# A change to a kernel

A Trainium2 kernel in raw Bass. Each change is traced through the code before it is run; then its result is given, and at the end why.

## The inputs

From the reference program:

~~~python
kernel_name = 'mk_rec_standalone_d1_rec_r8_c9d8d2'
_drawn_inputs = setup_inputs
def setup_inputs(seed: int=0):
    np.random.seed(seed)
    _w = jnp.asarray
    def _rec_inputs():
        import jax
        import jax.numpy as jnp
        _rk = jax.random.key(seed)
        r_x = -0.0002422 + 0.999987 * jax.random.normal(jax.random.fold_in(_rk, 1), (2048, 50, 32), jnp.float32)
        return r_x
    r_x = _rec_inputs()
    def _L0_rec_setup():
        import jax, jax.numpy as jnp
        import numpy as np
        B, N, D, T, HOPS = (2048, 50, 32, 2, 1)
        key = jax.random.key(seed)
        ks = jax.random.split(key, 12)
        s = 0.05
        return {'x': jax.random.normal(ks[0], (B, N, D), jnp.float32), 'masker_param': jax.random.normal(ks[1], (T, N * D, N * N), jnp.float32) * s, 'masker_bias': jax.random.normal(ks[2], (T, N * N), jnp.float32) * s, 'weight': jax.random.normal(ks[3], (HOPS, D, D), jnp.float32) * s, 'w_ih': jax.random.normal(ks[4], (3 * D, D), jnp.float32) * s, 'w_hh': jax.random.normal(ks[5], (3 * D, D), jnp.float32) * s, 'b_ih': jax.random.normal(ks[6], (3 * D,), jnp.float32) * s, 'b_hh': jax.random.normal(ks[7], (3 * D,), jnp.float32) * s, 'bn_gamma': jnp.ones((T * N * D,), jnp.float32), 'bn_beta': jnp.zeros((T * N * D,), jnp.float32), 'ln_gamma': jnp.ones((T, N, D), jnp.float32), 'ln_beta': jnp.zeros((T, N, D), jnp.float32), 'attn_w': jax.random.normal(ks[8], (1, D), jnp.float32) * s, 'attn_b': jax.random.normal(ks[9], (1,), jnp.float32) * s}
    _L0_rec_all = _L0_rec_setup()
    _L0_rec_in = {k: v for k, v in _L0_rec_all.items() if k in ('masker_param', 'masker_bias', 'weight', 'w_ih', 'w_hh', 'b_ih', 'b_hh', 'bn_gamma', 'bn_beta', 'ln_gamma', 'ln_beta', 'attn_w', 'attn_b')}
    del _L0_rec_all
    return {'r_x': r_x, 'L0_rec_masker_param': _L0_rec_in['masker_param'], 'L0_rec_masker_bias': _L0_rec_in['masker_bias'], 'L0_rec_weight': _L0_rec_in['weight'], 'L0_rec_w_ih': _L0_rec_in['w_ih'], 'L0_rec_w_hh': _L0_rec_in['w_hh'], 'L0_rec_b_ih': _L0_rec_in['b_ih'], 'L0_rec_b_hh': _L0_rec_in['b_hh'], 'L0_rec_bn_gamma': _L0_rec_in['bn_gamma'], 'L0_rec_bn_beta': _L0_rec_in['bn_beta'], 'L0_rec_ln_gamma': _L0_rec_in['ln_gamma'], 'L0_rec_ln_beta': _L0_rec_in['ln_beta'], 'L0_rec_attn_w': _L0_rec_in['attn_w'], 'L0_rec_attn_b': _L0_rec_in['attn_b']}
def setup_inputs(seed=0):
    import zlib
    import numpy as np
    out = dict(_drawn_inputs(seed))
    spreads = {'L0_rec_bn_gamma': (1.0, 0.2),
     'L0_rec_bn_beta': (0.0, 0.1),
     'L0_rec_ln_gamma': (1.0, 0.2),
     'L0_rec_ln_beta': (0.0, 0.1)}
    factors = {'L0_rec_masker_param': 4.958,
     'L0_rec_masker_bias': 8.0,
     'L0_rec_b_ih': 5.531,
     'L0_rec_b_hh': 5.806}
    for name, (base, spread) in spreads.items():
        noise = np.random.default_rng([zlib.crc32(name.encode()), seed]).standard_normal(out[name].shape)
        drawn = base * np.exp(spread * noise) if base else spread * noise
        out[name] = jnp.asarray(drawn.astype(out[name].dtype))
    for name, factor in factors.items():
        out[name] = (out[name] * factor).astype(out[name].dtype)
    return out
~~~

## The kernel

This version passes the check below. Parts that the changes do not touch are left out, as marked.

~~~python
import concourse.bass as bass
from concourse import mybir
from contextlib import ExitStack
fp32 = mybir.dt.float32
fp32r = mybir.dt.float32r
ALU = mybir.AluOpType
ACT = mybir.ActivationFunctionType
AX = mybir.AxisListType
B, N, D, T = 2048, 50, 32, 2
TN = T * N
P = 128
TILES = B // P
KX = N * D
KF = KX // P
KR = KX - KF * P
# ... lines 16 to 19 left out
GN = 10
# ... lines 21 to 26 left out
SH = P // 2
# ... lines 28 to 36 left out
BANK = 512
QB = 4
ROUNDS = 32 // QB
RC = QB * TN
XPARTS = 4
# ... lines 42 to 48 stand in the diff
F = TN * D
CB = 4
CW = CB * P
QC = (FC + 3) // 4
QR = FQ * QC
PR_BUFS = 6
def wait(eng, sem, value):
    if not (isinstance(value, int) and value <= 0):
        eng.wait_ge(sem, value)
def stage1(nc, psum, xT, W, adjT, ident_d):
    with ExitStack() as ctx:
        sb = lambda name, shape, dt=fp32: ctx.enter_context(nc.sbuf_tensor(name, shape, dt))
        sem = lambda name: ctx.enter_context(nc.semaphore(name))
# ... lines 62 to 70 left out
        rows = sb("rows", [P, 3, GN])
# ... lines 72 to 86 left out
        def _(sp):
            def load_x(bt, half):
                if bt >= 1:
                    sp.wait_ge(x_ready, 2 * bt - 1 + half)
                k0, k1 = XHALVES[half]
                sp.dma_start(x_raw[:, k0:k1, :], xT[bt, :, k0:k1, :]).then_inc(x_loaded[half], 16)
            def load_w(i, group, after):
                if after is not None:
                    sp.wait_ge(w_ready, after)
                sp.dma_start(w_raw[:, 2 * i:2 * i + 2, :], W[group, i] if isinstance(group, int) else
                             W[bass.ds(group, 1), i].rearrange("g p k n -> p (g k) n")).then_inc(w_loaded[i], 16)
            def store_tile(c, c2, tile, group):
                sp.wait_ge(at_ready, c + 1)
# ... lines 100 to 107 left out
            sp.dma_start(ident[:, :], ident_d).then_inc(ident_loaded, 16)
# ... lines 109 to 131 left out
            sp.wait_ge(at_stored[0], 32 * (ITERS * BLK // 2))
            sp.wait_ge(at_stored[1], 32 * (ITERS * BLK // 2))
# ... lines 134 to 144 left out
        def split_x_lo(dve, bt, half):
# ... lines 146 to 148 left out
            last = nc.vector.tensor_tensor(x_lo[:, k0:k1, cols], x_raw[:, k0:k1, :], x_hi[:, k0:k1, cols].bitcast(fp32),
                                           ALU.subtract)
            if half:
                last = nc.vector.tensor_tensor(x_lo[KR:P, KF, cols], x_raw[KR:P, KF, :], x_lo[KR:P, KF, cols].bitcast(fp32),
                                               ALU.subtract)
            last.then_inc(x_ready, 1)
# ... lines 155 to 165 left out
        def split_w_lo(dve, i, it):
            dve.wait_ge(w_hi_ready, it * NU + i + 1)
            k0, k1 = UNITS[i]
            if i < NU - 1:
                nc.vector.tensor_tensor(w_lo[:, k0:k1, :], w_raw[:, k0:k1, :],
                                        w_hi[:, k0:k1, :].bitcast(fp32), ALU.subtract).then_inc(w_ready, 1)
            else:
                nc.vector.tensor_tensor(w_lo[0:BIAS_HI, KF, :], w_raw[0:BIAS_HI, KC, :],
                                        w_lo[0:BIAS_HI, KF, :].bitcast(fp32), ALU.subtract).then_inc(w_ready, 1)
# ... lines 175 to 221 left out
        def _(dve):
            nc.vector.memset(an[:].rearrange("p c q h m -> p (c q h m)"), 0.0).then_inc(pad_zeroed, 1)
            dve.wait_ge(pad_zeroed, 1)
            def normalise(c, c2, start=False):
                dve.wait_ge(u_ready, c + 1)
                nc.vector.tensor_reduce(rows[:, 0], u[:, c2], AX.X, ALU.add).then_inc(dve_step, 1)
                dve.wait_ge(dve_step, 3 * c + 1)
                nc.vector.tensor_scalar_add(rows[:, 1], rows[:, 0], EPS_ROW).then_inc(dve_step, 1)
                dve.wait_ge(dve_step, 3 * c + 2)
                nc.vector.reciprocal(rows[:, 2], rows[:, 1]).then_inc(dve_step, 1)
# ... lines 232 to 234 left out
                nc.vector.tensor_tensor(an[:, c2, :, :, 0:N].rearrange("p q h m -> p h q m"),
                                        u[:, c2].rearrange("p (h q) m -> p h q m", h=2),
                                        rows[:, 2].rearrange("p (h q) -> p h q", h=2).unsqueeze(3).to_broadcast([P, 2, PAIRS, N]),
                                        ALU.mult).then_inc(an_ready, 1)
# ... lines 239 to 264 left out
        def _(pe):
            def transposes(c, c2, start=False):
# ... lines 267 to 269 left out
                for q in range(PAIRS):
                    last = nc.tensor.transpose(tr_out(c2)[:, q * P:(q + 1) * P],
                                               an[:, c2, q].rearrange("p h m -> p (h m)"), ident[:, :])
                last.then_inc(tr_done, 1)
            def window(it, w, blk, c, start=False, bank_free=False, none_before=False):
# ... lines 275 to 278 left out
                for i, (k0, k1) in enumerate(UNITS):
# ... lines 280 to 283 left out
                    for k in range(k0, k1):
# ... lines 285 to 288 left out
                        for n, (a, b, r) in enumerate(products):
                            last = nc.tensor.matmul(mm_out(w % 2), a[0:r, k, cols], b[0:r, k, :],
                                                    start=k == 0 and n == 0, stop=k == KF and n == 1)
                    if i == NU - 1:
                        last.then_inc(mm_done, 1)
                    elif w == BLK - 1:
                        last.then_inc(w_used, 1)
# ... lines 296 to 319 left out
def stage2(nc, psum, ins, adjT, hF, stats):
    with ExitStack() as ctx:
        sb = lambda name, shape, dt=fp32: ctx.enter_context(nc.sbuf_tensor(name, shape, dt))
        sem = lambda name: ctx.enter_context(nc.semaphore(name))
        adj = sb("adj_sb", [2 * N, 2, TN, SH])
        xs = sb("xs_sb", [2 * N, 2, SH, 2 * D])
        xg = sb("xg_sb", [P, 2, ROUNDS, N * QB])
        xg_hi = sb("xg_hi", [P, 2, ROUNDS, N * QB], fp32r)
        xg_lo = sb("xg_lo", [P, 2, ROUNDS, N * QB], fp32r)
        hG = sb("hG", [P, 2, TN, 32])
        hT = sb("hT", [P, TN, D])
        hC = sb("hC", [P, FC, P])
        ident = sb("ident2_sb", [P, P])
        m_hi = sb("m_hi", [P, 2, RC], fp32r)
# ... lines 334 to 341 stand in the diff
        biases = sb("biases_sb", [P, 2, 3])
        bias = sb("bias", [P, 3])
# ... lines 344 to 350 stand in the diff
        adj_loaded = [sem("adj_loaded0"), sem("adj_loaded1")]
        xg_loaded = [sem("xg_loaded0"), sem("xg_loaded1")]
        xg_hi_ready, xg_ready = sem("xg_hi_ready"), sem("xg_ready")
        ax_done, m_hi_ready, m_ready = sem("ax_done"), sem("m_hi_ready"), sem("m_ready")
        gate_done = [sem(f"{g}_done") for g in ("r", "z", "n")]
        r_ready, z_ready, n_in_ready, n_ready = sem("r_ready"), sem("z_ready"), sem("n_in_ready"), sem("n_ready")
        d_step, h_ready = sem("d_step"), sem("h_ready")
# ... lines 358 to 365 stand in the diff
            bank = {R_G: 2, Z_G: 3 + s % 2, N_G: 5 + s % 2}[gate]
            return psum[:, bank * BANK:bank * BANK + RC]
        turn_bank = psum[:, 7 * BANK:8 * BANK]
        batches = [(c, min(c + 4, FC)) for c in range(0, FC, 4)]
        assert len(batches) == ROUNDS - 1
        block = ctx.enter_context(nc.Block())
        @block.sync
        def _(sp):
            def load_adj(tile, r):
                sp.dma_start(adj[:, r], adjT[tile].rearrange("h m c s -> (h m) c s")).then_inc(adj_loaded[r], 16)
                sp.dma_start(xs[:, r], ins["xz"][tile]).then_inc(adj_loaded[r], 16)
            def load_xg(tile, r):
                sp.dma_start(xg[:, r], ins["xg"][tile]).then_inc(xg_loaded[r], 16)
            def iteration(it, more):
                for r in range(2):
                    tile = it * 2 + r
                    if more:
                        sp.wait_ge(ax_done, (tile + 1) * ROUNDS)
                        load_adj(tile + 2, r)
                    sp.wait_ge(h_ready, (tile + 1) * ROUNDS)
                    if more:
                        load_xg(tile + 2, r)
            for dst, src in ((wT4, "wT4"), (wih, "wihT"), (whh4, "whhT4"), (biases, "biases")):
                sp.dma_start(dst[:], ins[src]).then_inc(consts_loaded, 16)
            load_xg(0, 0)
            load_adj(0, 0)
            sp.dma_start(ident[:], ins["ident"]).then_inc(ident_loaded, 16)
# ... lines 393 to 398 left out
            for n in range(len(batches)):
                sp.wait_ge(hC_stored[n], 16 * TILES)
        @block.scalar
        def _(act):
# ... lines 403 to 405 left out
            def x_hi(it, r, k):
                if k == 0:
                    act.wait_ge(xg_loaded[r], (it + 1) * 16)
                    wait(act, gate_done[Z_G], it * S if r else it * S - ROUNDS)
                g = slice(k * XG, (k + 1) * XG)
                nc.scalar.copy(xg_hi[:, r, g], xg[:, r, g]).then_inc(xg_hi_ready, 1)
            def m_halves(it, s):
                act.wait_ge(ax_done, it * S + s + 1)
                nc.scalar.copy(m_hi[:, s % 2], ax_bank(s)).then_inc(m_hi_ready, 1)
            def evacuate(tile, n):
                act.wait_ge(turned, tile * len(batches) + n + 1)
                wait(act, hC_stored[n], 16 * tile)
                c0, c1 = batches[n]
                nc.scalar.copy(hC[:, c0:c1, :].rearrange("p c b -> p (c b)"),
                               turn_bank[:, 0:(c1 - c0) * P]).then_inc(hC_ready, 1)
            def store(tile, n):
                act.wait_ge(hC_ready, tile * len(batches) + n + 1)
                c0, c1 = batches[n]
                nc.scalar.dma_start(hF[tile, :, c0:c1, :], hC[:, c0:c1, :]).then_inc(hC_stored[n], 16)
            def turn(it, more):
                for s in range(S):
                    r, q = divmod(s, ROUNDS)
                    if q and (r or not (isinstance(it, int) and it == 0)):
                        evacuate(it * 2 + r - 1, q - 1)
                    if s + 1 < S or more:
                        wait(act, gate_done[Z_G], it * S + s)
# ... lines 432 to 438 left out
                    wait(act, n_in_ready, it * S + s)
# ... lines 440 to 457 left out
        def _(dve):
# ... lines 459 to 462 left out
            for j in range(4):
                q = slice(D * j, D * j + D)
                nc.vector.tensor_copy(wd[q, 0, :, q], psum[q, 0:3 * D].rearrange("p (g e) -> p g e", g=3))
                last = nc.vector.tensor_copy(wd[q, 1, :, q], whh4[q, :].rearrange("p (g e) -> p g e", g=3))
            last.then_inc(blocks_ready, 1)
            nc.vector.tensor_tensor(bias[:], biases[:, 0], biases[:, 1], ALU.add).then_inc(bias_ready, 1)
            dve.wait_ge(wd_hi_ready, 1)
            nc.vector.tensor_tensor(wd_lo[:], wd[:], wd_hi[:].bitcast(fp32), ALU.subtract).then_inc(wd_ready, 1)
            dve.wait_ge(bias_ready, 1)
            def m_halves(it, s):
                dve.wait_ge(m_hi_ready, it * S + s + 1)
                nc.vector.tensor_tensor(m_lo[:, s % 2], ax_bank(s), m_hi[:, s % 2].bitcast(fp32),
                                        ALU.subtract).then_inc(m_ready, 1)
            def by_masker(ap):
                return ap.rearrange("p (t c) -> p t c", t=T)
            def update(it, s):
                dve.wait_ge(gate_done[N_G], it * S + s + 1)
                dve.wait_ge(r_ready, it * S + s + 1)
                nc.vector.scalar_tensor_tensor(out=n_in[:, s % 2], in0=gate_bank(N_G, s), scalar=bias[:, N_G:N_G + 1],
                                               in1=r_gate[:], op0=ALU.add, op1=ALU.mult).then_inc(n_in_ready, 1)
            def finish(it, s):
# ... lines 484 to 487 left out
                x_b = xg[:, r, q].unsqueeze(1).to_broadcast([P, T, N * QB])
                nc.vector.tensor_tensor(by_masker(diff), x_b, by_masker(n_gate), ALU.subtract).then_inc(d_step, 1)
                dve.wait_ge(d_step, base + 1)
                dve.wait_ge(z_ready, it * S + s + 1)
                nc.vector.tensor_tensor(diff, diff, z_gate, ALU.mult).then_inc(d_step, 1)
# ... lines 493 to 498 stand in the diff
                    dve.wait_ge(h_ready, (tile + 1) * ROUNDS)
                    wait(dve, turned, tile * len(batches))
                c = slice(k * TC, (k + 1) * TC)
                nc.vector.transpose(hT[:, c], hG[:, r, c]).then_inc(hT_ready, 1)
            def turn(it, more):
                for s in range(S):
# ... lines 505 to 512 stand in the diff
                        turn_rows(it, r, 0)
                    elif q < TPARTS - 1 and r:
                        turn_rows(it, 0, q + 1)
                    elif q < TPARTS - 1 and not (isinstance(it, int) and it == 0):
                        turn_rows(it - 1, 1, q + 1)
            m_halves(0, 0)
            turn(0, True)
            with dve.Fori(1, TILES // 2 - 1) as it:
                turn(it, True)
# ... lines 522 to 568 stand in the diff
                    g = slice(k * XG, (k + 1) * XG)
                    TT(xg_lo[:, r, g], xg[:, r, g], xg_hi[:, r, g].bitcast(fp32), ALU.subtract).then_inc(xg_ready, 1)
# ... lines 571 to 582 stand in the diff
            nc.tensor.matmul(psum[:, 0:3 * D], wT4[:], wih[:], start=True, stop=True).then_inc(g_product, 1)
            pe.wait_ge(wd_ready, 1)
            def aggregate(s):
                r, q = divmod(s, ROUNDS)
                out_ = ax_bank(s).rearrange("p (c g) -> p c g", g=QB)
                for gi in range(QB):
                    for i in range(2):
                        b = 32 * i + q * QB + gi
                        last = nc.tensor.matmul(out_[SH * i:SH * i + SH, :, gi], xs[:, r, b, :], adj[:, r, :, b], start=True, stop=True)
                last.then_inc(ax_done, 1)
            def gates(it, s, more):
# ... lines 594 to 602 left out
                for gate in (R_G, N_G, Z_G):
                    if gate == Z_G:
                        if q and (r or not (isinstance(it, int) and it == 0)):
                            turn_chunks(it * 2 + r - 1, q - 1)
                        wait(pe, h_ready, it * S + s - 1)
                    elif gate == N_G:
                        wait(pe, h_ready, it * S + s - 1)
                    else:
                        wait(pe, r_ready, it * S + s)
                    terms = []
                    for part, (hi, lo) in enumerate(((m_hi[:, s % 2], m_lo[:, s % 2]), xb)):
                        terms += [(wd_lo[:, part, gate], hi), (wd_hi[:, part, gate], lo), (wd_hi[:, part, gate], hi)]
                    for i, (w, m) in enumerate(terms):
                        last = nc.tensor.matmul(gate_bank(gate, s), w, m, start=i == 0, stop=i == len(terms) - 1)
                    last.then_inc(gate_done[gate], 1)
            def turn_chunks(tile, n):
# ... lines 619 to 624 stand in the diff
                                               features[:, c * P:(c + 1) * P], ident[:])
                last.then_inc(turned, 1)
            def turn(it, more):
# ... lines 628 to 635 left out
            with pe.Fori(1, TILES // 2 - 1) as it:
                turn(it, True)
            turn(TILES // 2 - 1, False)
            for n in range(len(batches)):
                turn_chunks(TILES - 1, n)
def stage3(nc, psum, ins, hF, stats, out):
# ... lines 642 to 651 stand in the diff
        square_mask = sb("square_mask_sb", [P, D])
        pool_mask = sb("pool_mask_sb", [P, FC + 1, D])
        spread = sb("spread_sb", [TN, FC, P], fp32r)
        fold_out = sb("fold_out_sb", [P, T * D])
        par = sb("par_sb", [P, 4, FC])
        aw = sb("awF_sb", [P, 1])
        ab = sb("abF_sb", [P, 1])
        rowpar = sb("rowpar_sb", [TN, 3, D])
# ... lines 660 to 667 stand in the diff
        sums = sb("sums_sb", [P, 2])
        c0 = sb("c0_sb", [P, 1])
        csum = sb("csum_sb", [P, 1])
# ... lines 671 to 674 left out
        spread_raw = h[0:TN, 1].rearrange("p c b -> p (c b)")[:, 0:FC * P]
        sq = sb("sq3", [P, 3, CW])
        sqp = sb("sqp3", [P, 3, CW])
# ... lines 678 to 684 stand in the diff
        w = sb("w3", [P, 3, CB, TN])
        wT = sb("wT3", [TN, 3, CW])
        w_hi = sb("w_hi3", [TN, CW], fp32r)
        w_lo = sb("w_lo3", [TN, CW], fp32r)
# ... lines 689 to 697 stand in the diff
        qs_ready, qt_done, qt_read = sem("qs_ready"), sem("qt_done"), sem("qt_read")
        var_ready, rstd_ready, shifted, exp_ready, w_ready = (sem(n) for n in ("var_ready", "rstd_ready", "shifted", "exp_ready", "w3_ready"))
        row_step = sem("row_step")
# ... lines 701 to 704 left out
        bank = lambda b, cols=CW, rows=P: psum[0:rows, b * BANK:b * BANK + cols]
# ... lines 706 to 708 left out
        k_bank = psum[:, 7 * BANK:8 * BANK]
# ... lines 710 to 712 left out
        batches = [[k for k, c in enumerate(order) if c % QC == n] for n in range(QC)]
# ... lines 714 to 718 left out
        POOL_FIRST = batches[SUMS_AT][-1]
        block = ctx.enter_context(nc.Block())
        loads = [(ident[:], ins["ident"]), (quarter[:], ins["quarter"]),
                 (score_mask[:], ins["score_mask"]), (square_mask[:], ins["square_mask"]),
                 (pool_mask[:], ins["pool_mask"]), (spread_raw, ins["spread"]), (fold_out[:], ins["fold_out"]),
                 (par[:], ins["par"]), (aw[:], ins["aw"]), (ab[:], ins["attn_b"].partition_broadcast(P)),
# ... lines 725 to 731 stand in the diff
                p = i % 2
                for n in range(QC):
                    cs = slice(n, FC, QC)
                    if i >= 2:
                        sp.wait_ge(pr_ready, FC * (i - 2) + 1 + max(order.index(c) for c in range(n, FC, QC)))
                    for k in range(CB):
                        sp.dma_start(h[:, p, cs, k * P:(k + 1) * P], hF[i * CB + k, :, cs, :]).then_inc(h_loaded[p][n], 16)
            def store(sp, i):
                sp.wait_ge(res_ready, i + 1)
                sp.dma_start(out[:, i * CW:(i + 1) * CW], res[:, i % 2]).then_inc(stored[i % 2], 16)
            load_h(0)
            sp.wait_ge(spread_ready, 1)
# ... lines 744 to 747 left out
            for i in (NBLK - 2, NBLK - 1):
                store(sp, i)
            for p in range(2):
                sp.wait_ge(stored[p], 16 * (NBLK // 2))
        @block.vector
        def _(dve):
            n = [0]
            def step(ins_):
                n[0] += 1
# ... lines 757 to 789 stand in the diff
            step(V.tensor_tensor(A[:], par[:, 0], inv[:], ALU.mult))
            step(V.tensor_tensor(Amu[:], A[:], mu[:], ALU.mult))
            step(V.tensor_tensor(C[:], par[:, 1], Amu[:], ALU.subtract))
            step(V.tensor_reduce(sums[:, 1:2], C[:], AX.X, ALU.add))
            step(V.tensor_tensor(CLA[:], C[:], LA[:], ALU.mult))
            dve.wait_ge(k_done, 1)
            step(V.tensor_scalar(c0[:], k_bank[:, 3 * SW:3 * SW + 1], 1.0 / F, None, ALU.mult))
            step(V.tensor_scalar(Csq[:], C[:], c0[:], None, ALU.subtract))
# ... lines 798 to 800 left out
            V.tensor_copy(score_cols[:, :, QR:QR + 1], A[:].unsqueeze(2)).then_inc(cols_ready, 1)
# ... lines 802 to 807 left out
            dve.wait_ge(k_done, 2)
            step(V.tensor_copy(K[:, :, 0:TN], k_bank[:, 0:3 * SW].rearrange("p (k c) -> p k c", k=3)[:, :, 0:TN]))
            step(V.tensor_scalar(K[:, 1], K[:, 1], ab[:], None, ALU.add))
            V.tensor_copy(csum[:], k_bank[:, 3 * SW + 1:3 * SW + 2]).then_inc(cols_ready, 1)
            dve.wait_ge(cols_ready, 2)
# ... lines 813 to 815 left out
            def rstep(ins_):
                m[0] += 1
                ins_.then_inc(row_step, 1)
            def last_step():
                dve.wait_ge(row_step, m[0])
            def softmax(i):
                dve.wait_ge(sums_done, i + 1)
                wait(dve, qt_done, i)
# ... lines 824 to 826 left out
                rows = qt_bank.rearrange("p (s j r) -> p s j r", s=CB, j=4)
# ... lines 828 to 849 left out
                V.tensor_tensor(scores(0), rows[:, :, :, 0:QR],
                                K[:, 2].rearrange("p (j r) -> p j r", j=4).unsqueeze(1).to_broadcast([P, CB, 4, QR]),
                                ALU.add).then_inc(qt_read, 1)
# ... lines 853 to 876 left out
                V.tensor_tensor(nodes(sc[:, 1, :, 0:TN]), live, spread_t(mx[:, 0]), ALU.subtract).then_inc(shifted, 1)
# ... lines 878 to 889 left out
                V.tensor_tensor(w[:, 0], w[:, 2], per_row(rs, TN), ALU.mult).then_inc(w_ready, 1)
                yield
                dve.wait_ge(w_ready, 2 * i + 1)
                V.tensor_tensor(w[:, 1], w[:, 0], per_row(nm, TN), ALU.mult).then_inc(w_ready, 1)
            def pool(i):
# ... lines 895 to 898 left out
                V.tensor_tensor(w_lo[:], wT[:, 0], w_hi[:].bitcast(fp32), ALU.subtract).then_inc(w_lo_ready, 1)
                for k, c in enumerate(order):
                    g = i * FC + k
                    dve.wait_ge(wb_done, g + 1)
                    wait(dve, pr_used, g - PR_BUFS + 1)
                    V.scalar_tensor_tensor(out=pr[:, g % PR_BUFS], in0=h[:, i % 2, c, :], scalar=nmu[:, c:c + 1], in1=wb_bank(k),
                                           op0=ALU.add, op1=ALU.mult).then_inc(pr_ready, 1)
# ... lines 906 to 923 left out
        def _(act):
            act.wait_ge(loaded, 16 * len(loads))
            nc.scalar.copy(spread[:].rearrange("p c f -> p (c f)"), spread_raw).then_inc(spread_ready, 1)
            act.wait_ge(step_done, ST_VARF)
            nc.scalar.activation(std[:], var[:], ACT.Sqrt, scale=1.0 / B, bias=eps[:]).then_inc(std_done, 1)
            act.wait_ge(step_done, ST_CSQ)
            def square(i, k):
                c = order[k]
                act.wait_ge(h_loaded[i % 2][c % QC], 16 * CB * (i // 2 + 1))
                if k in on_pe:
                    g = i * len(on_pe) + on_pe.index(k)
                    wait(act, sq_used, g - 2)
                    nc.scalar.activation(sq[:, g % 3], h[:, i % 2, c, :], ACT.Square, bias=Csq[:, c:c + 1],
                                         scale=A[:, c:c + 1]).then_inc(sq_ready, 1)
                else:
                    g = i * len(on_pool) + on_pool.index(k)
                    wait(act, sqp_used, g - 2)
                    nc.scalar.activation(sqp[:, g % 3], h[:, i % 2, c, :], ACT.Square, bias=Csq[:, c:c + 1],
                                         scale=A[:, c:c + 1]).then_inc(sqp_ready, 1)
            def copy_weights(i):
                for k in range(3):
                    act.wait_ge(wT_done, 3 * i + k + 1)
                    if k == 0:
                        wait(act, wb_done, FC * i)
                        wait(act, w_lo_ready, i)
                        wait(act, res_done, i)
# ... lines 950 to 953 left out
            for i in range(NBLK):
                first = sum(len(batches[n]) for n in range(ahead(i)))
# ... lines 956 to 968 left out
        def _(pool):
            n = len(on_pool)
            def gather(i):
                wait(pool, sums_done, i)
                for m in range(1, n):
# ... lines 974 to 978 left out
                    last = nc.gpsimd.tensor_tensor(acc[:], a, b, ALU.add)
                    last.then_inc(sqp_used, 2 if m == 1 else 1)
                pool.wait_ge(sqp_used, (i + 1) * n)
                nc.gpsimd.memset(mark[:], 0.0).then_inc(acc_ready, 1)
            for i in range(NBLK):
                gather(i)
# ... lines 985 to 996 stand in the diff
            MM(k_bank[:, 3 * SW:3 * SW + 1], ones[:], sums[:, 0:1], start=True, stop=True).then_inc(k_done, 1)
            pe.wait_ge(step_done, ST_CSQ)
            k_row(0, LA)
            k_row(1, LBA)
            k_row(2, CLA)
            MM(k_bank[:, 3 * SW + 1:3 * SW + 2], ones[:], sums[:, 1:2], start=True, stop=True).then_inc(k_done, 1)
            pe.wait_ge(cols_ready, 1)
            def sums_of(i, n):
                if n == 0:
                    wait(pe, qs_ready, i)
# ... lines 1007 to 1017 left out
                if n == QC - 1:
                    pe.wait_ge(acc_ready, i + 1)
                    MM(q_bank[0:D, :], square_mask[:], acc[:], start=False, stop=True).then_inc(sums_done, 1)
            def turn_sums(i):
                pe.wait_ge(qs_ready, i + 1)
                wait(pe, qt_read, i)
                wait(pe, wT_ready, 3 * i)
                for s in range(CB):
                    last = nc.tensor.transpose(qt_bank[:, s * P:(s + 1) * P], qs[:, s * P:(s + 1) * P], ident[:])
                last.then_inc(qt_done, 1)
            def turn_weights(i, k):
# ... lines 1029 to 1031 left out
                elif k == 1:
                    wait(pe, res_ready, i)
                else:
                    pe.wait_ge(wT_ready, 3 * i + 1)
                for s in range(CB):
                    last = nc.tensor.transpose(wT_bank(k)[:, s * P:(s + 1) * P], w[:, k, s], ident[:])
                last.then_inc(wT_done, 1)
            def spread_weights(i, n):
                first = i * FC + batches[n][0]
                before = first - len(batches[n - 1])
                for k in batches[n]:
                    c = order[k]
                    wait(pe, pr_ready, min(before + place[k] + 1, first))
                    MM(wb_bank(k), spread[:, c], w_lo[:], start=True, stop=False)
                    MM(wb_bank(k), spread[:, c], w_hi[:], start=False, stop=True).then_inc(wb_done, 1)
            def pool_chunk(i, k):
                g, c = i * FC + k, order[k]
                pe.wait_ge(pr_ready, g + 1)
                if k == 0:
                    wait(pe, o_ready, i)
                parts = [(0, c), (1, FC)] if c == half else [(int(c > half), c)]
                for t, col in parts:
                    j = 2 * t + c % 2
                    in_group = [x for x in order if x % 2 == c % 2 and (x <= half if t == 0 else x >= half)]
                    last = MM(o_bank[D * j:D * j + D, :], pool_cols[:, col], pr[:, g % PR_BUFS],
                              start=c == in_group[0], stop=c == in_group[-1])
                last.then_inc(pr_used, 1)
            def finish(i):
                last = None
                pe.wait_ge(o_ready, i + 1)
                pe.wait_ge(wT_ready, 3 * i + 3)
                wait(pe, res_ready, i)
                MM(res_bank, fold_out[:], O_sb[:], start=True, stop=False)
                for k in range(3):
                    last = MM(res_bank, rowblk[:, k].rearrange("p t d -> p (t d)"), wT[:, k], start=False, stop=k == 2)
                last.then_inc(res_done, 1)
# ... lines 1068 to 1070 left out
            for i in range(NBLK):
# ... lines 1072 to 1074 left out
                if i == 0:
                    pe.wait_ge(cols_ready, 2)
                turn_weights(i, 0)
                pe.wait_ge(w_lo_ready, i + 1)
                for n in range(QC):
# ... lines 1080 to 1086 left out
                    if n:
                        for k in batches[n - 1]:
                            pool_chunk(i, k)
                    if n == SUMS_AT and i + 1 < NBLK:
                        assert not left
                        turn_sums(i + 1)
# ... lines 1093 to 1111 stand in the diff
    masker = (FQ * c[None, :] + q[:, None]) // N
    pool = (d[:, None, None] == r) & np.ones((P, FC + 1, 1), bool)
    mixed = FC // 2
    pool[:, mixed] &= (masker[:, mixed] == 0)[:, None]
    pool[:, FC] &= (masker[:, mixed] == 1)[:, None]
    found = {
        "score_mask": r == FQ * (c % QC)[None, :, None] + q[:, None, None],
# ... lines 1119 to 1126 left out
def kernel(r_x, L0_rec_masker_param, L0_rec_masker_bias, L0_rec_weight, L0_rec_w_ih, L0_rec_w_hh, L0_rec_b_ih, L0_rec_b_hh,
# ... lines 1128 to 1132 left out
    to = lambda a: np.asarray(a)
    gates = np.stack([to(L0_rec_b_ih).reshape(3, D), to(L0_rec_b_hh).reshape(3, D)]).transpose(2, 0, 1)
    def chunks(a, below):
        rest, zeros = a[KF * P:], np.zeros((BIAS_HI - KR - 1, a.shape[1]), a.dtype)
        end = np.zeros((P - KLAST, a.shape[1]), a.dtype)
        return np.concatenate([a[:KF * P], rest, rest, rest, below, zeros, below, end]).reshape(KC + 1, P, -1)
    def pairs(x):
        a = x.reshape(TILES, 2, 2, 32, N, D).transpose(2, 0, 4, 1, 3, 5).reshape(2, TILES, N, SH, D)
        z = np.zeros_like(a[0])
        return np.stack([np.concatenate([a[0], z], axis=-1), np.concatenate([z, a[1]], axis=-1)], axis=1).reshape(TILES, 2 * N, SH, 2 * D)
    arrays = {
        "xT": chunks(x.reshape(TILES, 2, 2, 32, KX).transpose(0, 2, 1, 3, 4).reshape(B, KX).T, np.ones((1, B), x.dtype)).reshape(KC + 1, P, TILES, P).transpose(2, 1, 0, 3),
# ... lines 1145 to 1151 stand in the diff
        "wihT": to(L0_rec_w_ih).T,
        "whhT4": np.tile(to(L0_rec_w_hh).T, (4, 1)),
        "biases": np.tile(gates, (4, 1, 1)),
        "par": np.stack([to(a).reshape(FC, FQ, D).transpose(1, 2, 0).reshape(P, FC)
                         for a in (L0_rec_bn_gamma, L0_rec_bn_beta, L0_rec_ln_gamma, L0_rec_ln_beta)], axis=1),
        "rowpar": np.stack([to(a).reshape(TN, D) for a in (L0_rec_bn_beta, L0_rec_ln_gamma, L0_rec_ln_beta)], axis=1),
        "aw": np.tile(to(L0_rec_attn_w).reshape(D, 1), (FQ, 1)),
# ... lines 1159 to 1163 left out
    ins = {name: nc.dram_tensor(name, a.shape, mybir.dt.from_np(a.dtype), kind="ExternalInput").ap() for name, a in arrays.items()}
# ... lines 1165 to 1168 left out
~~~

## The check

Each version is built for the chip and then run in the instruction-level simulator with its race detector on. The run must end, and the outputs must be finite and agree with the reference within bounds. A version can fail by a data race, a semaphore race, a deadlock, NaN or inf, wrong values, a read of memory that it has not written, or a refusal by the build. The simulator fills memory that was never written with NaN and refuses most reads of bytes that still belong to an earlier tile.

## Change 1, to the kernel above

~~~diff
--- before.py
+++ after.py
@@ -42,7 +42,6 @@
 XG = ROUNDS // XPARTS
 TPARTS = 4
 TC = TN // TPARTS
-LAST_V = 3 * TN // 5
 R_G, Z_G, N_G = 0, 1, 2
 FQ = P // D
 FC = TN // FQ
@@ -334,8 +333,6 @@
         m_lo = sb("m_lo", [P, 2, RC], fp32r)
         r_gate = sb("r_gate", [P, RC])
         n_in = sb("n_in", [P, 2, RC])
-        part = sb("part", [P, TN, 8])
-        share = sb("share", [P, 1])
         wT4 = sb("wT4_sb", [D, P])
         wih = sb("wih_sb", [D, 3 * D])
         whh4 = sb("whh_sb", [P, 3 * D])
@@ -344,7 +341,6 @@
         wd = sb("wd", [P, 2, 3, P])
         wd_hi = sb("wd_hi", [P, 2, 3, P], fp32r)
         wd_lo = sb("wd_lo", [P, 2, 3, P], fp32r)
-        means, devs = stats
         consts_loaded, ident_loaded = sem("consts_loaded"), sem("ident_loaded")
         g_product, zeroed, blocks_ready = sem("g_product"), sem("zeroed"), sem("blocks_ready")
         wd_hi_ready, wd_ready, bias_ready = sem("wd_hi_ready"), sem("wd_ready"), sem("bias_ready")
@@ -358,8 +354,7 @@
         hT_ready = sem("hT_ready")
         turned, hC_ready = sem("turned"), sem("hC_ready")
         hC_stored = [sem(f"hC_stored{n}") for n in range((FC + 3) // 4)]
-        pool_step, share_ready, last_step = sem("pool_step"), sem("share_ready"), sem("last_step")
-        hG_free = [sem("hG_free0"), sem("hG_free1")]
+        bn_done = sem("bn_done")
         S = 2 * ROUNDS
         ax_bank = lambda s: psum[:, (s % 2) * BANK:(s % 2) * BANK + RC]
         def gate_bank(gate, s):
@@ -493,6 +488,13 @@
                 dve.wait_ge(d_step, base + 2)
                 nc.vector.tensor_tensor(hG[:, r, :, q * QB:(q + 1) * QB], diff.rearrange("p (c g) -> p c g", g=QB),
                                         n_gate.rearrange("p (c g) -> p c g", g=QB), ALU.add).then_inc(h_ready, 1)
+            def statistics(tile, n):
+                dve.wait_ge(turned, tile * len(batches) + n + 1)
+                c0, c1 = batches[n]
+                for c in range(c0, c1):
+                    last = nc.vector.bn_stats(stats[:, bass.ds(tile, 1), c, :].rearrange("p i v -> p (i v)"),
+                                              turn_bank[:, (c - c0) * P:(c - c0 + 1) * P])
+                last.then_inc(bn_done, 1)
             def turn_rows(it, r, k):
                 tile = it * 2 + r
                 if k == 0:
@@ -505,8 +507,8 @@
                     if s + 1 < S or more:
                         m_halves(it + (s + 1) // S, (s + 1) % S)
                     update(it, s)
-                    if s % ROUNDS == 0:
-                        wait(dve, hG_free[s // ROUNDS], it)
+                    if s % ROUNDS and (s > ROUNDS or not (isinstance(it, int) and it == 0)):
+                        statistics(it * 2 + s // ROUNDS - 1, s % ROUNDS - 1)
                     finish(it, s)
                     r, q = divmod(s, ROUNDS)
                     if q == ROUNDS - 1:
@@ -522,47 +524,11 @@
             turn(TILES // 2 - 1, False)
             for k in range(1, TPARTS):
                 turn_rows(TILES // 2 - 1, 1, k)
-            h, mean, dev = hG[:, 1, 0:LAST_V], means[:, TILES - 1, 0:LAST_V], devs[:, TILES - 1, 0:LAST_V]
-            nc.vector.tensor_reduce(mean, h, AX.X, ALU.add).then_inc(last_step, 1)
-            dve.wait_ge(last_step, 1)
-            nc.vector.tensor_scalar(mean, mean, 1.0 / 32, None, ALU.mult).then_inc(last_step, 1)
-            dve.wait_ge(last_step, 2)
-            dve.wait_ge(hT_ready, TILES * TPARTS)
-            nc.vector.tensor_tensor(h, h, mean.unsqueeze(2).to_broadcast([P, LAST_V, 32]), ALU.subtract).then_inc(last_step, 1)
-            dve.wait_ge(last_step, 3)
-            nc.vector.tensor_tensor(h, h, h, ALU.mult).then_inc(last_step, 1)
-            dve.wait_ge(last_step, 4)
-            nc.vector.tensor_reduce(dev, h, AX.X, ALU.add)
+            for n in range(len(batches)):
+                statistics(TILES - 1, n)
         @block.gpsimd
         def _(pool):
             TT = nc.gpsimd.tensor_tensor
-            nc.gpsimd.memset(share[:], 1.0 / 32).then_inc(share_ready, 1)
-            pool.wait_ge(share_ready, 1)
-            def statistics(it, r, first=0):
-                tile = it * 2 + r
-                step = [tile * 14]
-                def chain(ins_):
-                    step[0] = step[0] + 1
-                    ins_.then_inc(pool_step, 1)
-                    pool.wait_ge(pool_step, step[0])
-                h, p, width = hG[:, r, first:], part[:, first:], TN - first
-                mean = p[:, :, 1:2]
-                pool.wait_ge(h_ready, (tile + 1) * ROUNDS)
-                chain(TT(p, h[:, :, 0:8], h[:, :, 8:16], ALU.add))
-                chain(TT(p, p, h[:, :, 16:24], ALU.add))
-                chain(TT(p, p, h[:, :, 24:32], ALU.add))
-                for g in (4, 2, 1):
-                    chain(TT(p[:, :, 0:g], p[:, :, 0:g], p[:, :, g:2 * g], ALU.add))
-                for to in (mean, means[:, bass.ds(tile, 1), first:].rearrange("p i c -> p c i")):
-                    chain(TT(to, p[:, :, 0:1], share[:].unsqueeze(1).to_broadcast([P, width, 1]), ALU.mult))
-                pool.wait_ge(hT_ready, (tile + 1) * TPARTS)
-                chain(TT(h, h, mean.to_broadcast([P, width, 32]), ALU.subtract))
-                chain(TT(h, h, h, ALU.mult))
-                for g in (16, 8, 4, 2):
-                    chain(TT(h[:, :, 0:g], h[:, :, 0:g], h[:, :, g:2 * g], ALU.add))
-                TT(devs[:, bass.ds(tile, 1), first:].rearrange("p i c -> p c i"), h[:, :, 0:1], h[:, :, 1:2],
-                   ALU.add).then_inc(hG_free[r], 1)
-                pool.wait_ge(hG_free[r], it + 1)
             def x_lo(tile, r):
                 for k in range(XPARTS):
                     pool.wait_ge(xg_hi_ready, tile * XPARTS + k + 1)
@@ -571,12 +537,8 @@
             x_lo(0, 0)
             x_lo(1, 1)
             with pool.Fori(0, TILES // 2 - 1) as it:
-                statistics(it, 0)
                 x_lo(it * 2 + 2, 0)
-                statistics(it, 1)
                 x_lo(it * 2 + 3, 1)
-            statistics(TILES // 2 - 1, 0)
-            statistics(TILES // 2 - 1, 1, LAST_V)
         @block.tensor
         def _(pe):
             pe.wait_ge(consts_loaded, 64)
@@ -619,6 +581,7 @@
                 c0, c1 = batches[n]
                 pe.wait_ge(hT_ready, tile * TPARTS + (c1 * FQ + TC - 1) // TC)
                 wait(pe, hC_ready, tile * len(batches) + n)
+                wait(pe, bn_done, tile * len(batches) + n)
                 features = hT[:].rearrange("p c d -> p (c d)")
                 for c in range(c0, c1):
                     last = nc.tensor.transpose(turn_bank[:, (c - c0) * P:(c - c0 + 1) * P],
@@ -642,10 +605,8 @@
     with ExitStack() as ctx:
         sb = lambda name, shape, dt=fp32: ctx.enter_context(nc.sbuf_tensor(name, shape, dt))
         sem = lambda name: ctx.enter_context(nc.semaphore(name))
-        means, devs = stats
         SW = 4 * QR
         ident = sb("ident3_sb", [P, P])
-        fold = sb("fold_sb", [P, P])
         quarter = sb("quarter_sb", [P, FQ, P])
         ones = sb("ones_sb", [P, P])
         score_mask = sb("score_mask_sb", [P, FC, D])
@@ -660,8 +621,6 @@
         t_mask = sb("t_mask_sb", [TN, T])
         rowblk = sb("rowblk", [TN, 3, T, D])
         eps = sb("eps3", [P, 1])
-        fsum = sb("fsum", [P, 2, TN])
-        mean_rep = sb("mean_rep", [P, TN])
         mu, var, std, inv = (sb(n, [P, FC]) for n in ("mu_sb", "var_sb", "bnstd_sb", "inv_sb"))
         nmu, A, Amu, C, Csq = (sb(n, [P, FC]) for n in ("nmu_sb", "A_sb", "Amu_sb", "C_sb", "Csq_sb"))
         LA, ALA, CLA, LBA, ALG = (sb(n, [P, FC]) for n in ("LA_sb", "ALA_sb", "CLA_sb", "LBA_sb", "ALG_sb"))
@@ -678,7 +637,7 @@
         acc = sb("acc3", [P, CW])
         pr = sb("pr3", [P, PR_BUFS, CW])
         qs = sb("qs", [P, CW])
-        mdev = pr[:].rearrange("p b c -> p (b c)")[:, 0:TILES * TN].rearrange("p (i c) -> p i c", i=TILES)
+        mdev = pr[:].rearrange("p b c -> p (b c)")[:, 0:2 * TILES * FC].rearrange("p (i c a) -> p i c a", i=TILES, a=2)
         st = sb("row_stats", [P, 9, CB])
         sc = sb("sc3", [P, 3, CB, SW])
         mx = sb("mx3", [P, 3, CB, T])
@@ -689,9 +648,9 @@
         O_sb = sb("O_sb", [P, CW])
         mark = sb("mark3", [1, 1])
         res = sb("res3", [T * D, 2, CW])
-        loaded, fold_loaded = sem("loaded3"), sem("fold_loaded")
+        loaded = sem("loaded3")
         step_done, std_done, spread_ready = sem("step_done"), sem("std_done"), sem("spread_ready")
-        folded, k_done, cols_ready = sem("folded"), sem("k_done"), sem("cols_ready")
+        k_done, cols_ready = sem("k_done"), sem("cols_ready")
         h_loaded = [[sem(f"h_loaded{p}{i}") for i in range(QC)] for p in range(2)]
         sq_ready, sq_used, sums_done = sem("sq_ready"), sem("sq_used"), sem("sums_done")
         sqp_ready, sqp_used, acc_ready = sem("sqp_ready"), sem("sqp_used"), sem("acc_ready")
@@ -725,7 +684,6 @@
                  (rowpar[:], ins["rowpar"]), (t_mask[:], ins["t_mask"])]
         @block.sync
         def _(sp):
-            sp.dma_start(fold[:], ins["fold"]).then_inc(fold_loaded, 16)
             for dst, src in loads:
                 sp.dma_start(dst, src).then_inc(loaded, 16)
             def load_h(i):
@@ -757,33 +715,24 @@
                 ins_.then_inc(step_done, 1)
                 dve.wait_ge(step_done, n[0])
             V = nc.vector
-            by_node = lambda ap: ap.rearrange("p i c -> p c i")
+            parts = stats[:].rearrange("p i c (a v) -> p i c a v", a=2)
+            part_mean, part_dev = parts[:, :, :, :, 1], parts[:, :, :, :, 2]
+            by_chunk = lambda ap: ap.rearrange("p i c a -> p c i a")
             step(V.memset(ones[:], 1.0))
             step(V.memset(eps[:], EPS))
             step(V.memset(K[:], 0.0))
             step(V.memset(rowblk[:], 0.0))
-            step(V.tensor_reduce(fsum[:, 0], by_node(means[:]), AX.X, ALU.add))
-            assert n[0] == ST_MEAN
-            dve.wait_ge(folded, 1)
-            step(V.tensor_scalar(mean_rep[:], k_bank[:, 0:TN], 1.0 / (4 * TILES), None, ALU.mult))
-            step(V.tensor_tensor(mdev, means[:], mean_rep[:].unsqueeze(1).to_broadcast([P, TILES, TN]), ALU.subtract))
+            step(V.tensor_reduce(mu[:], by_chunk(part_mean), AX.XY, ALU.add))
+            step(V.tensor_scalar(mu[:], mu[:], 1.0 / (2 * TILES), None, ALU.mult))
+            step(V.tensor_tensor(mdev, part_mean, mu[:].unsqueeze(1).unsqueeze(3).to_broadcast([P, TILES, FC, 2]), ALU.subtract))
             step(V.tensor_tensor(mdev, mdev, mdev, ALU.mult))
-            step(V.scalar_tensor_tensor(out=mdev, in0=mdev, scalar=32.0, in1=devs[:], op0=ALU.mult, op1=ALU.add))
-            step(V.tensor_reduce(fsum[:, 1], by_node(mdev), AX.X, ALU.add))
-            assert n[0] == ST_VAR
+            step(V.scalar_tensor_tensor(out=mdev, in0=mdev, scalar=P / 2, in1=part_dev, op0=ALU.mult, op1=ALU.add))
+            step(V.tensor_reduce(var[:], by_chunk(mdev), AX.XY, ALU.add))
+            assert n[0] == ST_VARF
             dve.wait_ge(loaded, 16 * len(loads))
             step(V.tensor_tensor(LA[:], par[:, 2], aw[:].to_broadcast([P, FC]), ALU.mult))
             step(V.tensor_tensor(LBA[:], par[:, 3], aw[:].to_broadcast([P, FC]), ALU.mult))
             step(V.tensor_reduce(sums[:, 0:1], par[:, 1], AX.X, ALU.add))
-            assert n[0] == ST_LA
-            for q in range(FQ):
-                rows = slice(D * q, D * q + D)
-                step(V.tensor_copy(mu[rows, :], mean_rep[rows, q:TN:FQ]))
-            dve.wait_ge(folded, 2)
-            for q in range(FQ):
-                rows = slice(D * q, D * q + D)
-                step(V.tensor_copy(var[rows, :], k_bank[rows, TN + q:2 * TN:FQ]))
-            assert n[0] == ST_VARF
             step(V.tensor_scalar(nmu[:], mu[:], -1.0, None, ALU.mult))
             dve.wait_ge(std_done, 1)
             step(V.reciprocal(inv[:], std[:]))
@@ -985,12 +934,7 @@
         @block.tensor
         def _(pe):
             MM = nc.tensor.matmul
-            pe.wait_ge(fold_loaded, 16)
-            pe.wait_ge(step_done, ST_MEAN)
-            MM(k_bank[:, 0:TN], fold[:], fsum[:, 0], start=True, stop=True).then_inc(folded, 1)
-            pe.wait_ge(step_done, ST_VAR)
-            MM(k_bank[:, TN:2 * TN], fold[:], fsum[:, 1], start=True, stop=True).then_inc(folded, 1)
-            pe.wait_ge(step_done, ST_VARF)
+            pe.wait_ge(step_done, ST_LA)
             def k_row(k, src):
                 for q in range(FQ):
                     MM(k_bank[:, k * SW + q:k * SW + q + FQ * (FC - 1) + 1:FQ], quarter[:, q], src[:], start=True, stop=True)
@@ -1093,19 +1037,17 @@
                 for k in batches[QC - 1]:
                     pool_chunk(i, k)
                 finish(i)
-ST_MEAN = 5
-ST_VAR = ST_MEAN + 5
-ST_LA = ST_VAR + 3
-ST_VARF = ST_LA + 2 * FQ
-ST_CSQ = ST_VARF + 9
+ST_VARF = 4 + 6
+ST_LA = ST_VARF + 3
+ST_CSQ = ST_LA + 9
 def program(nc, ins, out):
     adjT = nc.dram_tensor("adjT", [TILES, 2, N, TN, SH], fp32, kind="Internal").ap()
     hF = nc.dram_tensor("hF", [TILES, P, FC, P], fp32, kind="Internal").ap()
     with nc.psum_tensor("psum", [P, 8 * BANK], fp32) as psum:
         stage1(nc, psum, ins["xT"], ins["W"], adjT, ins["ident"])
-        with nc.sbuf_tensor("means", [P, TILES, TN], fp32) as means, nc.sbuf_tensor("devs", [P, TILES, TN], fp32) as devs:
-            stage2(nc, psum, ins, adjT, hF, (means, devs))
-            stage3(nc, psum, ins, hF, (means, devs), out)
+        with nc.sbuf_tensor("stats", [P, TILES, FC, 6], fp32) as stats:
+            stage2(nc, psum, ins, adjT, hF, stats)
+            stage3(nc, psum, ins, hF, stats, out)
 def masks(np, dtype):
     q, d = np.divmod(np.arange(P), D)
     c, r, tn = np.arange(FC), np.arange(D), np.arange(TN)
@@ -1145,7 +1087,6 @@
         "W": chunks(to(L0_rec_masker_param).transpose(1, 0, 2).reshape(KX, T * N * N),
                     to(L0_rec_masker_bias).reshape(1, T * N * N)).reshape(NU, 2, P, GROUPS, GW).transpose(3, 0, 2, 1, 4),
         "ident": np.eye(P, dtype=x.dtype),
-        "fold": np.tile(np.eye(D, dtype=x.dtype), (4, 4)),
         "xz": pairs(x),
         "xg": x.reshape(TILES, 4, ROUNDS, QB, N, D).transpose(0, 1, 5, 2, 4, 3).reshape(TILES, P, ROUNDS, N * QB),
         "wT4": np.tile(to(L0_rec_weight)[0].T, (1, 4)),
~~~

### Trace

1. The hunks, in order.
- `LAST_V`, `part`, `share` and `means, devs = stats` go.
- `pool_step`, `share_ready`, `last_step` and `hG_free` go; `bn_done` comes.
- New VectorE `statistics(tile, n)`: `bn_stats` from `turn_bank` (PSUM bank 7) into `stats`. It waits on `turned` and increments `bn_done`.
- In the VectorE `turn`, the `hG_free` wait is replaced by a call of `statistics`.
- The VectorE tail on `hG[:, 1, 0:LAST_V]` is replaced by seven `statistics(TILES - 1, n)`.
- The GpSimd `statistics` and its calls go; `x_lo` stays.
- `turn_chunks` gains a wait on `bn_done`.
- Stage 3 drops `fold`, `fsum`, `mean_rep`, `fold_loaded` and `folded`. `mdev` is reshaped to [P, 16, 25, 2]; `mu` and `var` come from `stats` directly.
- The TensorE prologue waits on `ST_LA`; the step constants are renumbered.
- `stats` is [P, 16, 25, 6] fp32; the "fold" input goes.

2. Numbers. TN = 100, FQ = 4, FC = 25, ROUNDS = 8, S = 16, TC = 25. `batches` is (0,4), (4,8), …, (20,24), (24,25), seven entries, which matches the assert ROUNDS − 1 = 7. `turn_bank` is `psum[:, 7 * BANK:8 * BANK]`, 512 fp32 columns on all 128 partitions. `stats` takes 16·25·6·4 = 9600 bytes per partition against 2·16·100·4 = 12800 before, so SBUF use shrinks.

3. Does the call condition of `statistics` match that of `turn_chunks`? The new line is `s % ROUNDS and (s > ROUNDS or not (it == 0))`, with tile `it*2 + s//ROUNDS − 1` and n = q − 1. TensorE has `q and (r or not (it == 0))` with `turn_chunks(it * 2 + r - 1, q - 1)`.
- it = 0: s = 9..15 give tile 0, n = 0..6.
- it = 3: s = 1..7 give tile 5, s = 9..15 tile 6.
- it = 7: tiles 13 and 14, and the tail adds tile 15.
Sixteen tiles of seven batches give 112 increments each of `turned` and `bn_done`. Every [tile, c] entry of `stats` is written once.

4. Can TensorE overwrite bank 7 while `bn_stats` reads it? Let g = 7·tile + n. `turn_chunks` waits `bn_done` ≥ g before its transposes, and `statistics` number g − 1 brings `bn_done` to g on its last `bn_stats`. For tile 0, n = 0 the value is 0 and `wait` skips it; for tile 15, n = 6 it is 111. In the other direction, `dve.wait_ge(turned, g + 1)` puts the read after the transposes. TensorE against VectorE is closed both ways by these two lines.

5. Who else reads bank 7? ScalarE's `evacuate(tile, n)`:
- `act.wait_ge(turned, tile * len(batches) + n + 1)`
- `wait(act, hC_stored[n], 16 * tile)`
- `nc.scalar.copy(hC[:, c0:c1, :]…, turn_bank[:, 0:(c1 - c0) * P]).then_inc(hC_ready, 1)`
Before the change this was the bank's only reader. Now `statistics` waits on the same semaphore and the same value, `turned` ≥ g + 1, and reads the same columns.

6. Is the ScalarE copy ordered against the `bn_stats` reads? First trip: it = 0, s = 9, tile 0, n = 0, and both engines wait for `turned` ≥ 1.
- ScalarE never waits on `bn_done`; the only wait on it is in `turn_chunks`.
- `statistics` has no wait on `hC_ready`.
- An indirect order through `update(0, 9)`? It waits `gate_done[N_G]` ≥ 10 and `r_ready` ≥ 10. `r_ready` comes from ScalarE in lines 432–457, which are left out. The printed ScalarE `turn` calls `evacuate(it * 2 + r - 1, q - 1)` at the top of step s, so evacuate(0, 0) stands at the top of s = 9.

7. Can `r_ready` = 10 be issued after that evacuate? In `gates(0, 9)` the order is R_G, N_G, then Z_G with `turn_chunks(0, 0)` in front of the Z matmuls. So the R result for step 9 exists before `turned` reaches 1, and the code permits either placement. The line `wait(act, n_in_ready, it * S + s)` in step s asks for `update(s − 1)`, and `wait(act, gate_done[Z_G], it * S + s)` for the Z gate of step s − 1. Whether r of step 9 follows the evacuate inside step 9 is in the left-out lines, so the main loop stays undecided.

8. The tail decides without those lines. After the last `turn`, TensorE runs `turn_chunks(15, n)` for n = 0..6, and VectorE runs `statistics(15, n)` back to back. Each has only the wait `turned` ≥ 106 + n. The stores must reach `hC_stored[n]` = 16·16, so ScalarE also evacuates tile 15, on `turned` ≥ 106 + n. For n = 3: TensorE waits `hC_ready` ≥ 108 and `bn_done` ≥ 108, transposes, and raises `turned` to 109. That one increment releases the 512-column ScalarE copy and four VectorE `bn_stats` on bank 7, all quadrants. No semaphore lies between them. The Trainium skill, "PSUM — Partial Sum Buffer", states that two different engines on one bank and quadrant at once collide, a ScalarE read with a VectorE read included, and that the hardware does not arbitrate. The two reads are an unordered bank conflict.

9. Can the new waits deadlock? `statistics` at step s needs `turn_chunks` of step s, which needs `hT_ready`, `hC_ready` ≥ g and `bn_done` ≥ g. The last comes from step s − 1 on VectorE. For tile 0: n = 0 needs `hT_ready` ≥ (16+24)//25 = 1, issued at s = 7. n = 1 needs 2, issued at the end of s = 8; n = 3 needs 88//25 = 3, issued at s = 9; n = 4 needs 104//25 = 4, issued at s = 10, before s = 13. All producers come earlier in VectorE's order, so no cycle forms.

10. Waits removed with the GpSimd block. `hG_free` guarded GpSimd's use of `hG`, which is gone; `hG` is now written and transposed on VectorE only. Removed too is `pool.wait_ge(h_ready, …)` ahead of `x_lo(it * 2 + 2, 0)`, which overwrites `xg_lo[:, r]`. `x_lo` waits `xg_hi_ready`, and `x_hi` at k = 0 waits `gate_done[Z_G]` ≥ it·16 − 8 for r = 0 and it·16 for r = 1. For tile 2 that is 8, the last gate matmuls that read tile 0's `xg_lo`. This chain closes the overwrite. The old chain on `hT_ready` also ordered the transposes of `hG[:, r]` before the next `finish` write; part of `finish` (484–487) is left out.

11. Stage 3. Four memsets and six steps give n = 10 = `ST_VARF`; LA, LBA and the sum give 13 = `ST_LA`, which covers `sums[:, 0:1]` for TensorE's first matmul. `mdev` spans 800 of 3072 columns of `pr`. The mean divides by 32 half-groups of 64 and the variance adds 64·dev² to the part sums, which fits 128 batch columns split in two. The Trainium skill does not give the six-value layout of `bn_stats`. The `scalar_tensor_tensor` now has four-dimensional operands, and `stats` is addressed by a register inside `Fori`; the builder's limits on these are not printed.

12. Weighing. The conflict on bank 7 between `evacuate` and `statistics` is unordered on every schedule, at the latest for tile 15 and possibly from tile 0. It lies in stage 2, ahead of any value fault in stage 3. A build refusal over the operands of step 11 would come earlier but rests on no printed line. The run is expected to stop on the PSUM bank conflict, a data race.

Verdict before the run: it fails with a data race (chance of passing: 14 in 100).

### Result

The version failed with a data race.

~~~text
PsumBankConflict: PSUM bank conflict (core 0): Activation READ(psum) and the earlier DVE READ(psum) both use PSUM bank 7, partitions 0-31, and nothing orders them: the earlier instruction is DVE instruction #1923 and engine Activation is only synchronized with DVE instructions through #1916.
Prior Instruction I-5602 : DVE BNStats out=[dt.float32@stats_set+2268:[[2400, 128], [1, 6]]] in=[dt.float32@psum_set+3968:[[4096, 128], [1, 128]]]  update:S[bn_done]++1
Current Instruction I-4287 : ACT TensorCopy wait:S[hC_stored0]>=240 out=[dt.float32@hC_set:[[3200, 128], [1, 512]]] in=[dt.float32@psum_set+3584:[[4096, 128], [1, 512]]]  update:S[hC_ready]++1
~~~

## Trying a fix

Step 8 found this conflict. The message shows it at n = 0: wait value 240 is 16·15, so evacuate(15, 0); DVE #1923's offset 2268 is tile 15, c = 3. Statistics must wait for the copy's `hC_ready`; the reverse wait likely deadlocks through `r_ready`.

~~~diff
--- before.py
+++ after.py
@@ -491,4 +491,5 @@
             def statistics(tile, n):
                 dve.wait_ge(turned, tile * len(batches) + n + 1)
+                dve.wait_ge(hC_ready, tile * len(batches) + n + 1)
                 c0, c1 = batches[n]
                 for c in range(c0, c1):
~~~

Each `bn_stats` now follows the copy of its own batch, and the next transposes still wait for both readers. The copy stands at the top of ScalarE's step and needs `bn_done` only from the preceding batch, so no printed cycle forms. The next `hC_ready` increment follows `bn_done`, so its count is safe. The unrun stage 3, with its assumed six-value layout of `bn_stats`, is the main remaining risk. Chance of passing: 86 in 100.

The patched version passed the check.

The run confirms that ordering `statistics` behind the ScalarE copy removes the report and exposes no second fault, though the patched version was not run on a chip. The patch cures the fault and gives up the overlap of copy and statistics on one batch. The `turned` wait kept in `statistics` is now implied by `hC_ready`. That the reverse wait would deadlock rests on left-out ScalarE lines and was not tried.

## Why change 1 failed

The rule comes from the simulator's message, which reports two engines' reads of one bank and quadrant that nothing orders, and from the Trainium skill, "PSUM — Partial Sum Buffer", by which two engines on one bank and quadrant at once collide, reads against reads included. In stage 2 before the change, `evacuate` was the bank's only printed reader, so ordering it against TensorE was enough. On a chip (not run) overlapping reads would raise the collision error and mostly return wrong data, so the harm is real.

The trace in hindsight. Step 8 decided it with the tail for tile 15. Three statements are too wide, and none alters the verdict. Step 5's "only reader" holds for stage 2 alone, since VectorE reads bank 7 as `k_bank` in stage 3. Step 9's "step s − 1" is step s − 2 for n = 0, because `statistics` is not called at q = 0; that producer is still earlier in VectorE's order. Step 9's "All producers" holds for `hT_ready` and `bn_done` only, since `hC_ready` comes from ScalarE's `evacuate` of the preceding batch.

Steps 7 and 10 rested on left-out lines and said so; step 8 inferred the tail's `evacuate` from the `hC_stored` count, and the message confirms it. The first report falls on tile 15, so the simulator raised no conflict in the main loop, which step 7 left open. The patched version leaves stage 3 untouched, so its passing run settles step 11's doubts on the `bn_stats` layout and the operands' build, in the simulator and not on a chip. The trace named no second fault, and the run showed none.

To carry over. When a change adds a ScalarE or VectorE access to a PSUM bank, check that it is ordered against every access of another engine to the same bank and quadrant, reads against reads included, and not only against the TensorE writer. Check the tail after the loop separately, since the loop's other waits are absent there.
